# A change to a kernel

A Trainium2 kernel in Tile. Each change is traced through the code before it is run; then its result is given, and at the end why.

## The inputs

From the reference program:

~~~python
kernel_name = 'mk_adaln_d2_jaxref_r8_508d01'
~~~

The reference program's inputs, by name, type and shape:

~~~text
L0_attn_x: float32 [32, 256, 128]
L0_attn_Wq: float32 [128, 128]
L0_attn_bq: float32 [128]
L0_attn_Wk: float32 [128, 128]
L0_attn_bk: float32 [128]
L0_attn_Wv: float32 [128, 128]
L0_attn_bv: float32 [128]
L0_attn_Wo: float32 [128, 128]
L0_attn_bo: float32 [128]
L0_attn_slopes: float32 [16]
L0_ffn_router_weight: float32 [128, 16]
L0_ffn_gate_up_proj: float32 [16, 128, 128]
L0_ffn_gate_up_proj_bias: float32 [16, 128]
L0_ffn_down_proj: float32 [16, 64, 128]
L0_ffn_down_proj_bias: float32 [16, 128]
L0_c: float32 [32, 128]
L0_wmod: float32 [128, 768]
L1_attn_W_query: float32 [16, 128, 8]
L1_attn_W_key: float32 [16, 128, 8]
L1_attn_W_val: float32 [16, 128, 8]
L1_attn_W_out: float32 [16, 8, 128]
L1_ffn_router_w: float32 [16, 128]
L1_ffn_Wg: float32 [16, 128, 64]
L1_ffn_Wu: float32 [16, 128, 64]
L1_ffn_Wd: float32 [16, 64, 128]
L1_ffn_Sg: float32 [128, 256]
L1_ffn_Su: float32 [128, 256]
L1_ffn_Sd: float32 [256, 128]
L1_ffn_shared_gate_w: float32 [128, 1]
L1_c: float32 [32, 128]
L1_wmod: float32 [128, 768]
~~~

## The kernel

This version passes the check below. Parts that the changes do not touch are left out, as marked.

~~~python
import math
from contextlib import ExitStack
import concourse.bass as bass
import concourse.tile as tile
from concourse import mybir
from concourse.masks import make_identity
from concourse._compat import with_exitstack
F32 = mybir.dt.float32
U32 = mybir.dt.uint32
I32 = mybir.dt.int32
AF = mybir.ActivationFunctionType
ALU = mybir.AluOpType
AX = mybir.AxisListType
PSUM = bass.MemoryType.PSUM
B, S, D = 32, 256, 128
H, HD = 16, 8
E, FI, FS = 16, 64, 256
EPS = 1e-5
P = 128
CB = 2
CT = CB * S
NT = CT // P
NCHUNK = B // CB
NQ = S // P
G, J, R = 2, 8, 16
ST, A, W = 4, 2, 32
R_ROW, R_COL = HD, HD + 1
# ... lines 28 to 34 stand in the diff
        self.first, self.end = GROUPS[k]
        self.l = self.first // NCHUNK
        self.tokens = (self.end - self.first) * CT
        self.stride = self.tokens + P
        self.rows = E * self.stride + P
        self.tiles = 2 * self.tokens // P + E
        self.batches = self.tiles // NT
        self.gathered = self.l == 0
HR = D + 2
H_W, H_ID = D, D + 1
NOWHERE = 4 * B * S
TILES = 2 * 8 * CT // P + E
V_BQ, V_BK, V_SQ, V_SK, V_KONE, V_QONE, V_BO, V_BG, V_BU, V_SG = 0, 2, 4, 6, 8, 9, 10, 11, 19, 27
NVEC = 28
@with_exitstack
def two_layers(
# ... lines 51 to 76 left out
    wd1: bass.AP,
# ... lines 78 to 81 left out
):
    nc = tc.nc
    scale = 1.0 / math.sqrt(HD)
    const = ctx.enter_context(tc.tile_pool(name="const", bufs=1))
    def loaded(name, src, shape, eng=None):
        t = const.tile(shape, F32, tag=name, name=name)
        (eng or nc.sync).dma_start(t, src)
        return t
    xs = []
    def load_x(c):
        t = const.tile([P, NT, D], F32, tag=f"x{c}", name=f"x{c}")
        nc.sync.dma_start(t, x[c * CB : (c + 1) * CB].rearrange("b (t p) f -> p (b t) f", p=P))
        xs.append(t)
    load_x(0)
    vec = loaded("vec", vecs, [P, NVEC], nc.scalar)
    wq = [loaded("wq0", wq0, [P, G * P])]
    wk = [loaded("wk0", wk0, [P, G * P])]
# ... lines 99 to 102 left out
    groups = [Group(k) for k in range(len(GROUPS))]
    for c in range(1, NCHUNK):
        load_x(c)
    wq.append(loaded("wq1", wq1, [P, G * P]))
    wk.append(loaded("wk1", wk1, [P, G * P]))
    wv.append(loaded("wv1", wv1, [P, D]))
    wo.append(loaded("wo1", wo1, [P, D]))
    wr1g = const.tile([P, E + 1], F32, tag="wr1g", name="wr1g")
    nc.sync.dma_start(wr1g[:, :E], wr1)
    wr.append(wr1g)
    sg = loaded("sg1", sg1, [P, FS])
    su = loaded("su1", su1, [P, FS])
    sd = loaded("sd1", sd1, [P, 2, D])
    dram = ctx.enter_context(tc.tile_pool(name="dram", bufs=1, space=bass.MemoryType.DRAM))
    hs = [dram.tile([g.rows, HR], F32, tag=f"hs{g.k}", name=f"hs{g.k}") for g in groups]
    ys = [
# ... lines 119 to 121 left out
        for g in groups
    ]
    rows = [dram.tile([B, 7 * D], F32, tag=f"rows{l}", name=f"rows{l}") for l in range(2)]
    bgt = dram.tile([E, 2, FI], F32, tag="bgt", name="bgt")
    ident = const.tile([P, P], F32, tag="ident", name="ident")
    make_identity(nc, ident)
# ... lines 128 to 130 left out
    pos = passing.enter_context(tc.tile_pool(name="pass", bufs=1)).tile([P, S], F32, tag="pos", name="pos")
    nc.gpsimd.iota(pos, [[1, S]], base=0, channel_multiplier=0, allow_small_or_imprecise_dtypes=True)
    iota_e = const.tile([P, NT, E], F32, tag="iota_e", name="iota_e")
    nc.gpsimd.iota(iota_e, [[0, NT], [1, E]], base=0, channel_multiplier=0, allow_small_or_imprecise_dtypes=True)
    vaug = []
    for i in range(2):
        t = const.tile([P, NT, G * ST, A, W], F32, tag=f"vaug{i}", name=f"vaug{i}")
        nc.gpsimd.memset(t, 0.0)
        for a in range(A):
            nc.gpsimd.memset(t[:, :, :, a, a * R + HD : a * R + HD + 1], 1.0)
        vaug.append(t)
    mpad = []
    for i in range(2):
        t = const.tile([P, G, NQ, J, R], F32, tag=f"mpad{i}", name=f"mpad{i}")
        nc.gpsimd.memset(t, 0.0)
        mpad.append(t)
    bqs = const.tile([P, G], F32, tag="bqs", name="bqs")
    nc.vector.tensor_scalar(
        bqs, vec[:, V_BQ : V_BQ + G], scale, vec[:, V_QONE : V_QONE + 1], ALU.mult, ALU.add
    )
    masks = const.tile([P, A], F32, tag="masks", name="masks")
# ... lines 152 to 155 left out
    nc.vector.tensor_scalar(kones, masks, vec[:, V_KONE : V_KONE + 1], None, ALU.mult)
    chosen = const.tile([P, NCHUNK, NT, 2], F32, tag="chosen", name="chosen")
    rowed = const.tile([P, NCHUNK, 2, NT], F32, tag="rowed", name="rowed")
    kadd = const.tile([P, G, S], F32, tag="kadd", name="kadd")
    for g in range(G):
        nc.vector.tensor_scalar(
            kadd[:, g, :], pos, vec[:, V_SK + g : V_SK + g + 1], vec[:, V_BK + g : V_BK + g + 1], ALU.mult, ALU.add
# ... lines 163 to 165 left out
    part = const.tile([P, 1], F32, tag="part", name="part")
    nc.gpsimd.iota(part, [[0, 1]], base=0, channel_multiplier=1, allow_small_or_imprecise_dtypes=True)
    below = const.tile([P, P], F32, tag="below", name="below")
    nc.vector.tensor_scalar(below, pos[:, :P], part, None, ALU.is_gt)
    ebase = {}
    for s_ in sorted({g.stride for g in groups}):
        ebase[s_] = const.tile([P, NT, E], F32, tag=f"ebase{s_}", name=f"ebase{s_}")
        nc.vector.tensor_scalar(ebase[s_], iota_e, float(s_), None, ALU.mult)
    ids = const.tile([P, TILES // 2, 2], U32, tag="ids", name="ids")
    nc.gpsimd.iota(ids, [[2 * P, TILES // 2], [1, 2]], base=0, channel_multiplier=2)
    empty = const.tile([P, HR], F32, tag="empty", name="empty")
    nc.gpsimd.memset(empty, 0.0)
    nc.gpsimd.iota(empty.bitcast(U32)[:, H_ID:], [[0, 1]], base=NOWHERE, channel_multiplier=0)
    for g in groups:
        nc.sync.dma_start(hs[g.k][E * g.stride :, :], empty)
    tile0 = const.tile([E, TILES], F32, tag="tile0", name="tile0")
    nc.gpsimd.iota(tile0, [[P, TILES]], base=0, channel_multiplier=0, allow_small_or_imprecise_dtypes=True)
    upto = const.tile([E, E], F32, tag="upto", name="upto")
    nc.vector.tensor_scalar(upto, pos[:E, :E], part[:E], None, ALU.is_ge)
    nc.vector.tensor_copy(wr1g[:, E : E + 1], vec[:, V_SG : V_SG + 1])
    aT = const.tile([FI + 1, NT, P], F32, tag="aT", name="aT")
    nc.gpsimd.memset(aT[FI : FI + 1], 2.0)
    passing.close()
    mods, acts, wms = [], [], []
    with tc.tile_pool(name="mod", bufs=2) as mp, tc.tile_pool(name="modp", bufs=2, space=PSUM) as mpp:
        def finished(m, l, shape):
            for k in (1, 4):
                nc.vector.tensor_scalar(m[:, k, :], m[:, k, :], 1.0, None, ALU.add)
            for k in (2, 5):
                sgn = mp.tile(list(shape), F32, tag="sgn", name=f"sgn{l}_{k}")
                nc.vector.tensor_scalar(sgn, m[:, k, :], 0.0, 2.0, ALU.is_ge, ALU.mult)
                neg = mp.tile(list(shape), F32, tag="neg", name=f"neg{l}_{k}")
                nc.vector.tensor_scalar(neg, m[:, k, :], -1.0, 0.25, ALU.mult, ALU.max)
                mag = mp.tile(list(shape), F32, tag="mag", name=f"mag{l}_{k}")
                nc.vector.tensor_tensor(mag, m[:, k, :], neg, ALU.max)
                nc.vector.scalar_tensor_tensor(m[:, k, :], sgn, -1.0, mag, ALU.add, ALU.mult)
        for l in range(2):
# ... lines 203 to 207 left out
            nc.scalar.activation(sig, ct, AF.Tanh, scale=0.5)
            act = mp.tile([P, B], F32, tag="silu", name=f"silu{l}")
            nc.vector.tensor_scalar(sig, sig, 0.5, 0.5, ALU.mult, ALU.add)
            nc.vector.tensor_tensor(act, ct, sig, ALU.mult)
            acts.append(act)
            wms.append(wm)
# ... lines 214 to 221 left out
            mods.append(m)
        wide_ = mp.tile([P, 2, B], F32, tag="wide", name="wide")
        nc.vector.tensor_copy(wide_[:, 0, :], bvc.to_broadcast([P, B]))
        nc.vector.tensor_copy(wide_[:, 1, :], vec[:, V_BO : V_BO + 1].to_broadcast([P, B]))
        bop = mpp.tile([B, D], F32, tag="bop", name="bop")
        nc.tensor.matmul(bop, wide_[:, 0, :], wo[0], start=True, stop=False)
        nc.tensor.matmul(bop, wide_[:, 1, :], ident, start=False, stop=True)
        for l in range(2):
            ps = [mpp.tile([B, 3, D], F32, tag="rps", name=f"rps{l}_{n}") for n in range(2)]
# ... lines 231 to 238 left out
            if l == 0:
                nc.vector.tensor_tensor(r[:, 6, :], r[:, 2, :], bop, ALU.mult)
# ... lines 241 to 244 left out
        nc.tensor.transpose(bt, vec[:, V_BG : V_BG + 2 * NPAIR], ident)
        bts = mp.tile([2 * NPAIR, P], F32, tag="bts", name="bts")
        nc.scalar.copy(bts, bt)
        for n in range(2):
            for a_ in range(2):
                nc.scalar.dma_start(
                    bgt.rearrange("(q a) n i -> a n q i", a=2)[a_, n],
                    bts[n * NPAIR : (n + 1) * NPAIR, a_ * FI : (a_ + 1) * FI],
                )
    scattered = [[] for _ in groups]
    returned = [[] for _ in groups]
    def apart(ins, group, kept):
        tc.declare_no_dep(ins.ins, group=group, reason="rows of their own")
        tc.add_to_no_dep_group(group, ins.ins)
        kept.append(ins.ins)
    def behind(ins, kept):
        for k in kept:
            tc.add_manual_dep(
                ins.ins,
                k.name,
                mybir.DependencyInfo(mybir.DependencyClass.Sync, mybir.DependencyReason.DATA),
                reason="reads rows of any of them",
            )
    def per_seq(t, i):
        return t[:, i * S : (i + 1) * S]
    def of_seq(t):
        return t.rearrange("p (i n) d -> p i n d", i=CB)
    def wide_row(r):
        return r.unsqueeze(2).to_broadcast([P, CB, NT // CB, D])
# ... lines 274 to 280 stand in the diff
    small = ctx.enter_context(tc.tile_pool(name="small", bufs=2))
    expp = ctx.enter_context(tc.tile_pool(name="expp", bufs=4))
    psc = ctx.enter_context(tc.tile_pool(name="psc", bufs=1, space=PSUM))
    ppv = ctx.enter_context(tc.tile_pool(name="ppv", bufs=1, space=PSUM))
    mm = ctx.enter_context(tc.tile_pool(name="pmm", bufs=1, space=PSUM))
    pe_ = ctx.enter_context(tc.tile_pool(name="pex", bufs=1, space=PSUM))
    ctx.enter_context(
        tc.manual_schedule(engines={et.PE, et.Activation, et.DVE, et.Pool, et.SP})
    )
    qas, kas, krs, q2s, exs, pvs, cus, ctxs = {}, {}, {}, {}, {}, {}, {}, {}
    xns, hTs, cxs, ps, routes, sts, zts = {}, {}, {}, {}, {}, {}, {}
    gbs, bcs, wogs, hrows, places, slots, yts, cnts = {}, {}, {}, {}, {}, {}, {}, {}
    def unit(t):
        b, w = divmod(t, 4)
        C, w2 = divmod(b, CB * G)
        return C, w2 // G, w2 % G, w // 2, w % 2
    NU = CHUNKS * CB * G * 4
    AHEAD = 10
    def single(name):
        return mm.tile([P, CT], F32, tag="mm", name=name)
    def stats(C, ab, n):
        l, c = where(C)
        u = f"_{ab}{C}"
        if n == 0:
            st = small.tile([P, NT, 6], F32, tag=f"st{ab}", name=f"st{u}")
            mv = small.tile([P, NT, 2], F32, tag=f"mv{ab}", name=f"mv{u}")
            sts[C, ab] = st, mv
        st, mv = sts[C, ab]
        for t in range(2 * n, 2 * n + 2):
            nc.vector.bn_stats(st[:, t, :], xs[c][:, t, :])
            nc.vector.bn_aggr(mv[:, t, :], st[:, t, :])
        if n == 1:
            ve = small.tile([P, NT], F32, tag=f"ve{ab}", name=f"ve{u}")
            nc.vector.tensor_scalar(ve, mv[:, :, 1], EPS, None, ALU.add)
            sts[C, ab] = ve, mv
    def power(C, ab):
        ve, mv = sts[C, ab]
        rstd = small.tile([P, NT], F32, tag=f"rstd{ab}", name=f"rstd_{ab}{C}")
        nc.gpsimd.tensor_tensor(rstd, ve, mhalf, ALU.pow)
        sts[C, ab] = rstd, mv
    def offset(C, ab):
        rstd, mv = sts[C, ab]
        off = small.tile([P, NT], F32, tag=f"off{ab}", name=f"off_{ab}{C}")
        nc.vector.scalar_tensor_tensor(off, mv[:, :, 0], -1.0, rstd, ALU.mult, ALU.mult)
        sts[C, ab] = off, rstd
    def norm(C, ab, n):
        l, c = where(C)
        u = f"_{ab}{C}"
        if n == 0:
            xns[C, ab] = once.tile([P, NT, D], F32, tag=f"xn{ab}", name=f"xn{u}")
        off, rstd = sts[C, ab]
        for t in range(2 * n, 2 * n + 2):
            nc.scalar.activation(
                xns[C, ab][:, t, :],
                xs[c][:, t, :],
                AF.Identity,
                bias=off[:, t : t + 1],
                scale=rstd[:, t : t + 1],
            )
    def turned(xn, u):
        p = single(f"xnT{u}")
        for t in range(NT):
            nc.tensor.transpose(p[:, t * P : (t + 1) * P], xn(t), ident)
# ... lines 344 to 346 left out
    def mod_a(C):
        l, c = where(C)
        hTs[C] = once.tile([P, CT], F32, tag="hT", name=f"hT_a{C}")
        for i in range(CB):
            b = c * CB + i
            nc.scalar.activation(
                per_seq(hTs[C], i),
# ... lines 354 to 356 left out
                scale=mods[l][:, 1, b : b + 1],
            )
    def fetch_rows(C):
        l, c = where(C)
        bcs[C] = work.tile([P, CB, 3, D], F32, tag="bc", name=f"bc_{C}")
        nc.sync.dma_start(
            bcs[C].rearrange("p i k d -> p i (k d)"),
            rows[l][c * CB : (c + 1) * CB, 2 * D : 5 * D].partition_broadcast(P),
        )
        if l == 0:
            gbs[C] = once.tile([P, CB, D], F32, tag="gb", name=f"gb_{C}")
            nc.sync.dma_start(
                gbs[C], rows[l][c * CB : (c + 1) * CB, 6 * D :].partition_broadcast(P)
            )
    def add_bias(C):
        l, c = where(C)
        if l == 0:
            nc.vector.tensor_tensor(
                of_seq(xs[c]), of_seq(xs[c]), wide_row(gbs[C]), ALU.add
            )
    def gate_wo(C):
        l, c = where(C)
        wogs[C] = once.tile([P, CB, D], F32, tag="wog", name=f"wog_{C}")
        nc.gpsimd.tensor_tensor(
            wogs[C], wo[l].unsqueeze(1).to_broadcast([P, CB, D]), bcs[C][:, :, 0, :], ALU.mult
        )
    def h_rows(C):
        xn = xns[C, "b"]
        nc.gpsimd.tensor_tensor(of_seq(xn), of_seq(xn), wide_row(bcs[C][:, :, 2, :]), ALU.mult)
        hrows[C] = work.tile([P, NT, 2, HR], F32, tag="hrow", name=f"hrow_{C}")
        nc.gpsimd.tensor_tensor(
            hrows[C][:, :, 0, :D].rearrange("p (i n) d -> p i n d", i=CB),
            of_seq(xn),
            wide_row(bcs[C][:, :, 1, :]),
# ... lines 391 to 403 stand in the diff
        lp = mm.tile([P, NT, E + l], F32, tag="mm", name=f"lp_{C}")
        for t in range(NT):
            nc.tensor.matmul(
                lp[:, t, :], hTs[C, "b"][:, t * P : (t + 1) * P], wr[l], start=True, stop=True
# ... lines 408 to 414 stand in the diff
        val = small.tile([P, NT, E], F32, tag="val", name=f"val{u}")
        m8 = small.tile([P, NT, 8], F32, tag="m8", name=f"m8{u}")
        i8 = small.tile([P, NT, 8], U32, tag="i8", name=f"i8{u}")
        ix = chosen[:, c] if l == 0 else small.tile([P, NT, 2], F32, tag="ix", name=f"ix{u}")
        def two(t):
            nc.vector.max(m8[:, t, :], val[:, t, :])
            nc.vector.max_index(i8[:, t, :], m8[:, t, :], val[:, t, :])
        if l == 0:
            nc.vector.tensor_copy(val, lp)
            yield
            two(0)
            yield
            two(1)
            two(2)
            yield
            two(3)
            d = small.tile([P, NT, 2], F32, tag="d", name=f"d{u}")
            nc.vector.tensor_tensor(
                d, m8[:, :, 0:2], m8[:, :, 0:1].to_broadcast([P, NT, 2]), ALU.subtract
            )
            top = small.tile([P, NT, 2], F32, tag="top", name=f"top{u}")
            nc.scalar.activation(top, d, AF.Exp)
        else:
            lg = small.tile([P, NT, E + 1], F32, tag="lg", name=f"lg{u}")
            nc.vector.tensor_copy(lg, lp)
            yield
            mx = small.tile([P, NT, 1], F32, tag="mx", name=f"mx{u}")
            nc.vector.tensor_reduce(mx[:, :, 0], lg[:, :, :E], AX.X, ALU.max)
            df = small.tile([P, NT, E], F32, tag="df", name=f"df{u}")
            nc.vector.tensor_tensor(df, lg[:, :, :E], mx.to_broadcast([P, NT, E]), ALU.subtract)
            ex = small.tile([P, NT, E], F32, tag="exr", name=f"exr{u}")
            nc.scalar.activation(ex, df, AF.Exp)
            zt = small.tile([P, NT, 1], F32, tag="zt", name=f"zt{u}")
            nc.scalar.activation(zt, lg[:, :, E : E + 1], AF.Tanh, scale=0.5)
            yield
            zts[C] = small.tile([P, NT, 1], F32, tag="z", bufs=4, name=f"z{u}")
            nc.vector.tensor_scalar(zts[C], zt, 1.0, 0.25, ALU.add, ALU.mult)
            sm = small.tile([P, NT, 1], F32, tag="sm", name=f"sm{u}")
            nc.vector.tensor_reduce(sm[:, :, 0], ex, AX.X, ALU.add)
            nc.vector.reciprocal(sm, sm)
            nc.vector.tensor_tensor(val, ex, sm.to_broadcast([P, NT, E]), ALU.mult)
            two(0)
            yield
# ... lines 458 to 460 left out
            top = m8
        nc.vector.tensor_copy(ix, i8[:, :, 0:2])
        yield
        rs = small.tile([P, NT, 1], F32, tag="rs", name=f"rs{u}")
        nc.vector.tensor_tensor(rs, top[:, :, 0:1], top[:, :, 1:2], ALU.add)
        nc.vector.reciprocal(rs, rs)
        nc.vector.scalar_tensor_tensor(
            hrows[C][:, :, :, H_W], top[:, :, 0:2], 0.5, rs.to_broadcast([P, NT, 2]), ALU.mult, ALU.mult
        )
        oh = small.tile([P, 2, NT, E], F32, tag="oh", name=f"oh{u}")
        for n in range(2):
            nc.vector.tensor_tensor(
                oh[:, n], iota_e, ix[:, :, n : n + 1].to_broadcast([P, NT, E]), ALU.is_equal
# ... lines 474 to 479 stand in the diff
            nc.gpsimd.memset(cnt[:, 0, :], 0.0)
        else:
            nc.gpsimd.tensor_copy(cnt[:, 0, :], cnts[C - 1][:, NT, :])
        for t in range(NT):
            nc.gpsimd.tensor_tensor(cnt[:, t + 1, :], cnt[:, t, :], both[:, t, :], ALU.add)
        cnts[C] = cnt
# ... lines 486 to 502 stand in the diff
        nc.vector.tensor_reduce(sf, oh, AX.X, ALU.add)
# ... lines 504 to 509 stand in the diff
            out=hs[g.k],
            out_offset=bass.IndirectOffsetOnAxis(ap=slots[C][:, k, t : t + 1], axis=0),
            in_=hrows[C][:, t, k, :],
            in_offset=None,
            bounds_check=g.rows - 1,
# ... lines 515 to 523 stand in the diff
        return gr
    shifts, gslots = {}, {}
    def y_slots(X):
        C = X - NCHUNK
        if C < 0:
            return
        oh = small.tile([P, 2, NT, E], F32, tag="oh2", bufs=1, name=f"oh2_{C}")
        for n in range(2):
            nc.vector.tensor_tensor(
                oh[:, n],
                iota_e,
                chosen[:, C, :, n : n + 1].to_broadcast([P, NT, E]),
                ALU.is_equal,
            )
        nc.vector.tensor_tensor(
            oh,
            oh,
            shifts[group_of(C).k].unsqueeze(1).unsqueeze(1).to_broadcast([P, 2, NT, E]),
            ALU.mult,
        )
        sh = small.tile([P, 2, NT], F32, tag="sh", name=f"sh_{C}")
        nc.vector.tensor_reduce(sh, oh, AX.X, ALU.add)
        gslots[C] = small.tile([P, 2, NT], U32, tag="gslot", name=f"gslot_{C}")
        nc.vector.tensor_tensor(gslots[C], sh, rowed[:, C], ALU.add)
    def y_gather(X, k):
        C = X - NCHUNK
# ... lines 550 to 552 left out
        if k == 0:
            yts[C] = work.tile([P, NT, D], F32, tag="y", name=f"yt{C}"), gate_rows(C)
        for t in range(NT):
            ins = nc.gpsimd.indirect_dma_start(
                out=yts[C][0][:, t, :],
                out_offset=None,
                in_=ys[g.k],
                in_offset=bass.IndirectOffsetOnAxis(ap=gslots[C][:, k, t : t + 1], axis=0),
                compute_op=ALU.add if k else ALU.bypass,
            )
            if k == 0 and t == 0:
                behind(ins, returned[g.k])
            yield
# ... lines 566 to 572 stand in the diff
                ys[g.k][r0 : r0 + 2 * CT, :].rearrange("(t p k) d -> k p t d", p=P, k=2)[k],
# ... lines 574 to 583 stand in the diff
        nc.vector.tensor_tensor(of_seq(y), of_seq(y), wide_row(gr), ALU.mult)
        nc.vector.tensor_tensor(xs[c], y, xs[c], ALU.add)
    gathers = {}
    def y_load(X, n):
        if X < NCHUNK:
            return
        if n == 0:
            gathers[X] = [y_gather(X, k) for k in range(2)]
        for _ in range(2):
            next(gathers[X][n // 2])
    def y_add(X):
        if X >= NCHUNK:
            y_added(X - NCHUNK)
    def proj_q(C, g):
        l, c = where(C)
        ps["q", C, g] = single(f"qp_{C}_{g}")
        nc.tensor.matmul(
            ps["q", C, g], wq[l][:, g * P : (g + 1) * P], hTs[C], start=True, stop=True
        )
    def keep_q(C, g):
        l, c = where(C)
        if g == 0:
            qas[C] = work.tile([P, G, CT], F32, tag="qa", name=f"qa_{C}")
        to, of = qas[C][:, g, :], ps["q", C, g]
        if l == 0:
            nc.scalar.activation(to, of, AF.Identity, bias=bqs[:, g : g + 1], scale=scale)
        else:
            nc.scalar.mul(to, of, scale)
    def proj_k(C, g):
        l, c = where(C)
        ps["k", C, g] = single(f"kp_{C}_{g}")
        nc.tensor.matmul(
            ps["k", C, g], wk[l][:, g * P : (g + 1) * P], hTs[C], start=True, stop=True
        )
    def mask_k(C, g, of):
        for a in range(A):
            nc.scalar.activation(
# ... lines 621 to 624 left out
                scale=masks[:, a : a + 1],
            )
    def keep_k(C, g):
        l, c = where(C)
        if g == 0:
            kas[C] = work.tile([P, A, G, CT], F32, tag="ka", name=f"ka_{C}")
        of = ps["k", C, g]
# ... lines 632 to 634 left out
        krs[C, g] = once.tile([P, CT], F32, tag="kr", name=f"kr_{C}_{g}")
        nc.vector.tensor_tensor(
            krs[C, g].rearrange("p (i s) -> p i s", i=CB),
            of.rearrange("p (i s) -> p i s", i=CB),
            kadd[:, g : g + 1, :].to_broadcast([P, CB, S]),
            ALU.add,
        )
    def keep_k2(C, g):
        if where(C)[0] == 0:
            mask_k(C, g, krs[C, g])
    def proj_v(C):
        l, c = where(C)
        vp = mm.tile([P, NT, D], F32, tag="mm", name=f"vp_{C}")
        for t in range(NT):
            nc.tensor.matmul(
                vp[:, t, :], hTs[C][:, t * P : (t + 1) * P], wv[l], start=True, stop=True
            )
        ps["v", C] = vp
    def keep_v(C):
        for a in range(A):
            nc.scalar.copy(
                vaug[C % 2][:, :, :, a, a * R : a * R + HD],
                ps["v", C].rearrange("p t (g a d) -> p t g a d", a=A, d=HD)[:, :, :, a, :],
            )
    def copy_pv(C, i):
        cus[C, i] = once.tile([P, G, S], F32, tag="cu", name=f"cu_{C}_{i}")
        nc.scalar.copy(cus[C, i], pvs[C, i])
    def turn_pv(C, i):
        tp = mm.tile([P, NQ * G * J, R], F32, tag="mm", name=f"tp_{C}_{i}")
        for n in range(NQ):
            for g in range(G):
                m = (n * G + g) * J
                nc.tensor.transpose(
                    tp[:, m : m + J, :].rearrange("p j r -> p (j r)"),
                    cus[C, i][:, g, n * P : (n + 1) * P],
                    ident,
                )
        ps["tp", C, i] = tp
    def divide(C, i):
        tp = ps["tp", C, i]
        rec = small.tile([P, NQ * G * J, 1], F32, tag="rec", name=f"rec_{C}_{i}")
        nc.vector.reciprocal(rec, tp[:, :, HD : HD + 1])
        cx = once.tile([P, NQ * G * J, HD], F32, tag="cx", name=f"cx_{C}_{i}")
        nc.vector.tensor_tensor(cx, tp[:, :, 0:HD], rec.to_broadcast([P, NQ * G * J, HD]), ALU.mult)
        cxs[C, i] = cx
    def turn_ctx(C, i):
        ps["c", C, i] = single(f"cT_{C}_{i}")
        for n in range(NQ):
            nc.tensor.transpose(
                ps["c", C, i][:, n * P : (n + 1) * P],
                cxs[C, i][:, n * G * J : (n + 1) * G * J].rearrange("p g d -> p (g d)"),
                ident,
            )
    def keep_ctx(C, i):
        if i == 0:
            ctxs[C] = once.tile([P, CT], F32, tag="ctxT", name=f"ctxT_{C}")
        nc.scalar.copy(per_seq(ctxs[C], i), ps["c", C, i][:, :S])
    def proj_o(C):
        ps["y", C] = mm.tile([P, NT, D], F32, tag="mm", name=f"y_{C}")
        for t in range(NT):
            nc.tensor.matmul(
                ps["y", C][:, t, :],
                ctxs[C][:, t * P : (t + 1) * P],
                wogs[C][:, t * CB // NT, :],
# ... lines 699 to 714 left out
    def shift_q(C, i):
        q2 = work.tile([P, G, S], F32, tag="q2", name=f"q2_{C}_{i}")
# ... lines 717 to 777 left out
        C = t // 16 + dc
        if 0 <= C < CHUNKS:
            what(C, *rest)
    def pair(kind, name):
        return psc.tile([P, 2, NQ * S], F32, tag=f"sc{kind}", name=name)
    def maxima_parts(t):
        C, i, s, a, half = unit(t)
# ... lines 785 to 797 left out
        def after():
            to = mpad[i][:, s, :, 4 * half + a : 4 * half + a + 3 : 2, R_ROW]
# ... lines 800 to 808 left out
        C, i, s, a, half = unit(t)
# ... lines 810 to 828 left out
    def values(t, n):
        C, i, s, a, _ = unit(t)
        if s == 0 and a == 0 and n == 0:
            pvs[C, i] = ppv.tile([P, G, S], F32, tag="pv", name=f"pv_{C}_{i}")
# ... lines 833 to 841 left out
    def bank(n, name):
        return pe_.tile([P, CT], F32, tag=f"e{n}", name=name)
# ... lines 844 to 851 left out
    weights = {}
# ... lines 853 to 868 left out
        weights[l] = wgu.rearrange("p e n -> p (e n)"), wdd.rearrange("p e d -> p (e d)")
    tables = {}
    def table_jobs(g):
# ... lines 872 to 876 left out
        end = once.tile([E, 1], F32, tag="end", name=f"end{k}")
# ... lines 878 to 914 left out
        def looked_up(p):
# ... lines 916 to 923 left out
            if g.gathered:
                shifts[k] = small.tile([P, E], F32, tag="shift", name=f"shift{k}")
# ... lines 926 to 928 left out
        return [
            (f"count{k}", count, counted),
            (f"add{k}", add_up, added_up),
            (f"look{k}", look_up, looked_up),
        ]
    hl, es, bgs, xTs, gus, acs, yps, yws, pst, mids = {}, {}, {}, {}, {}, {}, {}, {}, {}, {}
    def load(g, b):
        k = g.k
        hl[k, b] = work.tile([P, NT, HR], F32, tag="hl", bufs=5, name=f"hl{k}_{b}")
        for q, v in enumerate(held(tables[k][:, 1, b * NT : (b + 1) * NT], et.SP, g.rows - P)):
            ins = nc.sync.dma_start(hl[k, b][:, q, :], hs[k][bass.ds(v, P), :])
            if b == 0 and q == 0:
                behind(ins, scattered[k])
    def load_bias(g, b):
        k = g.k
        if g.l == 0:
            bgs[k, b] = once.tile([1, NT, 2 * FI], F32, tag="bg", name=f"bg{k}_{b}")
            flat = bgt.rearrange("e n i -> (e n i)").rearrange("(o f) -> o f", o=1)
            for q, v in enumerate(held(tables[k][:, 0, b * NT : (b + 1) * NT], et.SP, (E - 1) * P)):
                nc.sync.dma_start(bgs[k, b][:, q, :], flat[:, bass.ds(v, P)])
    def turn(g, b):
        k = g.k
        es[k, b] = held(tables[k][:, 0, b * NT : (b + 1) * NT], et.PE, (E - 1) * P)
        p = bank("a", f"t{k}_{b}").rearrange("p (q n) -> p q n", q=NT)
        for q in range(NT):
            nc.tensor.transpose(p[:, q, :], hl[k, b][:, q, :D], ident)
        pst[k, b] = p
    def keep_turned(g, b):
        k = g.k
        xTs[k, b] = once.tile([P, NT, P], F32, tag="xT", name=f"xT{k}_{b}")
        nc.scalar.copy(xTs[k, b], pst[k, b])
    def up(g, b):
        k = g.k
        p = bank("a", f"gu{k}_{b}")
# ... lines 963 to 967 left out
        for q in range(NT):
            nc.tensor.matmul(
                gus[k, b][:, q, :],
                xTs[k, b][:, q, :],
                weights[g.l][0][:, bass.ds(es[k, b][q], P)],
# ... lines 973 to 975 left out
    def act_1(g, b):
        k = g.k
        gate, upv = gus[k, b][:, :, :FI], gus[k, b][:, :, FI:]
        s = once.tile([P, NT, FI], F32, tag="s", name=f"s{k}_{b}")
        a_ = once.tile([P, NT, FI], F32, tag="a", name=f"a{k}_{b}")
        acs[k, b] = a_
        if g.l == 0:
            g1 = once.tile([P, NT, FI], F32, tag="g1", name=f"g1{k}_{b}")
            nc.vector.tensor_scalar(g1, gate, LIMIT, None, ALU.min)
            nc.vector.tensor_scalar(a_, upv, LIMIT, -LIMIT, ALU.min, ALU.max)
            mids[k, b] = s, g1
        else:
            nc.scalar.activation(s, gate, AF.Tanh, scale=0.5)
            nc.vector.scalar_tensor_tensor(a_, s, 1.0, gate, ALU.add, ALU.mult)
            nc.vector.tensor_tensor(a_, upv, a_, ALU.mult)
    def act_1b(g, b):
        if g.l == 0:
            s, g1 = mids[g.k, b]
            nc.scalar.activation(s, g1, AF.Tanh, scale=ALPHA / 2)
    def act_2(g, b):
        if g.l == 0:
            k = g.k
            s, g1 = mids[k, b]
            nc.vector.scalar_tensor_tensor(g1, s, 1.0, g1, ALU.add, ALU.mult)
            nc.vector.scalar_tensor_tensor(acs[k, b], acs[k, b], 1.0, g1, ALU.add, ALU.mult)
    def turn_act(g, b):
        k = g.k
        p = bank("b", f"aT{k}_{b}").rearrange("p (q n) -> p q n", q=NT)
        for q in range(NT):
            nc.tensor.transpose(p[:FI, q, :], acs[k, b][:, q, :], ident)
        pst["a", k, b] = p
    def keep_act(g, b):
        nc.scalar.copy(aT[:FI], pst["a", g.k, b][:FI])
    def down(g, b):
        k = g.k
        kk = FI + 1 - g.l
        yps[k, b] = bank("b", f"y{k}_{b}").rearrange("p (q n) -> p q n", q=NT)
        for q in range(NT):
            nc.tensor.matmul(
                yps[k, b][:, q, :],
                aT[:kk, q, :],
                weights[g.l][1][:kk, bass.ds(es[k, b][q], P)],
# ... lines 1018 to 1020 left out
    def weigh(g, b):
        k = g.k
        yws[k, b] = work.tile([P, NT, D], F32, tag="yw", bufs=3, name=f"yw{k}_{b}")
        nc.vector.tensor_tensor(
            yws[k, b], yps[k, b], hl[k, b][:, :, H_W : H_W + 1].to_broadcast([P, NT, D]), ALU.mult
        )
    def give(g, b, q):
        k = g.k
        ins = nc.gpsimd.indirect_dma_start(
            out=ys[k],
            out_offset=bass.IndirectOffsetOnAxis(
                ap=hl[k, b].bitcast(U32)[:, q, H_ID : H_ID + 1], axis=0
            ),
            in_=yws[k, b][:, q, :],
            in_offset=None,
            bounds_check=2 * g.tokens - 1,
            oob_is_err=False,
        )
        apart(ins, f"give{k}", returned[k])
    def put(g, b):
        k = g.k
        ins = nc.sync.dma_start(
# ... lines 1043 to 1048 stand in the diff
        hT = hTs[C, "b"]
        def gate_job(n):
            def pe(p):
                nc.tensor.matmul(p, sg[:, n * P : (n + 1) * P], hT, start=True, stop=True)
            def others(p):
                sas[C, n] = a_ = work.tile([P, CT], F32, tag="sa", name=f"sa{C}_{n}")
                nc.scalar.activation(a_, p, AF.Tanh, scale=0.5)
                nc.vector.scalar_tensor_tensor(a_, a_, 1.0, p, ALU.add, ALU.mult)
            return (f"sg{C}_{n}", pe, others)
        def up_job(n):
            def pe(p):
                nc.tensor.matmul(p, su[:, n * P : (n + 1) * P], hT, start=True, stop=True)
            def others(p):
                nc.vector.tensor_tensor(sas[C, n], p, sas[C, n], ALU.mult)
                if n == 1:
                    sgr[C] = once.tile([P, CB, D], F32, tag="gb", name=f"sgr{C}")
                    nc.sync.dma_start(
                        sgr[C],
                        rows[l][c * CB : (c + 1) * CB, 5 * D : 6 * D].partition_broadcast(P),
                    )
            return (f"su{C}_{n}", pe, others)
        def down_pe(p):
            so = p.rearrange("p (t d) -> p t d", t=NT)
            for t in range(NT):
                for n in range(2):
                    nc.tensor.matmul(
                        so[:, t, :],
                        sas[C, n][:, t * P : (t + 1) * P],
                        sd[:, n, :],
# ... lines 1078 to 1080 left out
        def down_others(p):
            so = p.rearrange("p (t d) -> p t d", t=NT)
            o = work.tile([P, NT, D], F32, tag="sa", name=f"so_{C}")
            for t in range(NT):
                nc.vector.scalar_tensor_tensor(
                    o[:, t, :],
                    so[:, t, :],
                    zts[C][:, t, :],
                    sgr[C][:, t * CB // NT, :],
                    ALU.mult,
                    ALU.mult,
                )
            return lambda: nc.vector.tensor_tensor(xs[c], o, xs[c], ALU.add)
        return [gate_job(0), up_job(0), gate_job(1), up_job(1), (f"so{C}", down_pe, down_others)]
# ... lines 1095 to 1123 stand in the diff
            assert done[g.k] < 16 * (g.first + NCHUNK - 3) + 13, (g.k, done[g.k])
    last_of_0 = max(done[g.k] for g in groups if g.l == 0)
    plan(20, early, fetch_weights, 0)
    plan(last_of_0 + 1, early, fetch_weights, 1)
    def store(C):
        nc.sync.dma_start(
            out[(C - NCHUNK) * CB : (C - NCHUNK + 1) * CB].rearrange("b (t p) f -> p (b t) f", p=P),
            xs[C - NCHUNK],
        )
    END = 0
    out_from = 0
    for g in groups:
        if g.l == 0:
            continue
        out_from = max(out_from, done[g.k] + 1)
# ... lines 1139 to 1148 stand in the diff
        for n in range(2):
            stats(C, "a", n)
        power(C, "a")
        offset(C, "a")
        if C == 0:
            for n in range(2):
                norm(C, "a", n)
            turn_a(C)
            mod_a(C)
            for g_ in range(G):
                proj_k(C, g_)
                keep_k(C, g_)
                proj_q(C, g_)
# ... lines 1162 to 1165 left out
    for t in range(-AHEAD, END):
        place = t % 16
        m2, after2 = weigh_parts(t) if 0 <= t < NU else ([], None)
        m1, after1 = maxima_parts(t + AHEAD) if t + AHEAD < NU else ([], None)
# ... lines 1170 to 1172 left out
        if place in on_pe_mid:
            do(t, *on_pe_mid[place])
        then = [others(p) for others, p in after_job]
        after_job.clear()
        for f, args in early.get(t, ()):
            f(*args)
        for stage in on_others[place]:
# ... lines 1180 to 1186 left out
        for f in then:
            if f:
                f()
        for stage in on_others_late.get(place, ()):
            if t < 0 and stage[0] is offset and t // 16 + stage[1] == 1:
                continue
            do(t, *stage)
        for f, args in behind_.get(t, ()):
            f(*args)
        if 2 <= t <= NU + 1:
            values(t // 2 * 2 - 1, t % 2)
        if place in on_pe and not (t < 0 and on_pe[place][0] is proj_v):
            do(t, *on_pe[place])
# ... lines 1200 to 1214 stand in the diff
    f = {k: np.asarray(v) for k, v in d.items()}
    c = np.ascontiguousarray
    def heads(w):
        o = np.zeros((w.shape[0], G, J, R), np.float32)
        o[..., :HD] = w.reshape(w.shape[0], G, J, HD)
        return o.reshape(w.shape[0], G * P)
    def rows(v):
        return heads(v[None]).reshape(G, P).T
    def at(r, v):
        o = np.zeros((J, R, G), np.float32)
        o[:, r, :] = np.broadcast_to(v, (H,)).reshape(G, J).T
        return o.reshape(P, G)
    def down(w):
        return c(w.reshape(NPAIR, 2 * FI, D).transpose(1, 0, 2)).reshape(P, NPAIR * D)
# ... lines 1229 to 1231 left out
    vec[:, V_BQ : V_BQ + G] = rows(f["L0_attn_bq"])
    vec[:, V_BK : V_BK + G] = rows(f["L0_attn_bk"])
    vec[:, V_SQ : V_SQ + G] = at(R_ROW, f["L0_attn_slopes"])
    vec[:, V_SK : V_SK + G] = at(R_COL, f["L0_attn_slopes"])
    vec[:, V_KONE] = at(R_ROW, np.float32(1))[:, 0]
    vec[:, V_QONE] = at(R_COL, np.float32(1))[:, 0]
# ... lines 1238 to 1242 left out
    sel = np.zeros((NPAIR, 2, FI, E), np.float32)
# ... lines 1244 to 1246 left out
    gu = f["L0_ffn_gate_up_proj"]
    return {
# ... lines 1249 to 1261 left out
        "wg0": wide(gu[:, :, ::2]),
        "wu0": wide(gu[:, :, 1::2]),
        "wd0": down(f["L0_ffn_down_proj"]),
# ... lines 1265 to 1272 left out
        "wd1": down(f["L1_ffn_Wd"]),
# ... lines 1274 to 1277 left out
def kernel(**inputs):
# ... lines 1279 to 1289 left out
    args["out"] = nc.dram_tensor("out_0_dram", (B, S, D), F32, kind="ExternalOutput").ap()
# ... lines 1291 to 1294 left out
~~~

## The check

Each version is built for the chip and then run in the instruction-level simulator with its race detector on. The run must end, and the outputs must be finite and agree with the reference within bounds. A version can fail by a data race, a semaphore race, a deadlock, NaN or inf, wrong values, a read of memory that it has not written, or a refusal by the build. The simulator fills memory that was never written with NaN and refuses most reads of bytes that still belong to an earlier tile. Tile gives a tile its slot at its first write; tiles of one tag take their slots in the order in which the code first writes them, while other ready work may be reordered; a deadlock over slots is found when the kernel is built. The race detector takes semaphore waits and drains, with what follows from them, as order. Queue order serves between TensorE's matmuls and transposes, except in the row-tile case below; on another engine it does not order a compute instruction's write after an earlier compute instruction's read, whatever the distance. It also counts as data races, when nothing orders them, two engines on one PSUM bank and 32-partition quadrant, reads included; two matmuls from different row tiles of one tiling mode into one bank and quadrant; and two Pool instructions in which different Q7 cores both read or both write the same 16 partitions, the cores being counted from each operand's start partition. A wait on an engine's compute instruction covers its earlier compute instructions. Most reads of SBUF or PSUM bytes last written under another tensor's name are refused, padding included.

## Change 1, to the kernel above

~~~diff
--- before.py
+++ after.py
@@ -28,7 +28,8 @@
 NPAIR = E // 2
 ALPHA, LIMIT = 1.702, 7.0
 CHUNKS = 2 * NCHUNK
-GROUPS = ((0, 8), (8, 16), (16, 24), (24, 29), (29, 32))
+GROUPS = ((0, 8), (8, 16), (16, 24), (24, 29), (29, 31))
+LAST = CHUNKS - 1
 class Group:
     def __init__(self, k):
         self.k = k
@@ -274,7 +275,7 @@
     def where(C):
         return divmod(C, NCHUNK)
     def group_of(C):
-        return next(g for g in groups if g.first <= C < g.end)
+        return next((g for g in groups if g.first <= C < g.end), None)
     et = mybir.EngineType
     work = ctx.enter_context(tc.tile_pool(name="work", bufs=2))
     once = ctx.enter_context(tc.tile_pool(name="once", bufs=1))
@@ -391,13 +392,19 @@
             ALU.add,
         )
     def h_twice(C):
+        if C == LAST:
+            return
         at = (C - group_of(C).first) * NT
         nc.vector.tensor_copy(hrows[C].bitcast(U32)[:, :, :, H_ID], ids[:, at : at + NT, :])
         nc.scalar.copy(hrows[C][:, :, 1, :D], hrows[C][:, :, 0, :D])
     def turn_b(C):
         ps["tb", C] = turned(lambda t: hrows[C][:, t, 0, :D], f"_b{C}")
     def keep_h(C):
-        hTs[C, "b"] = work.tile([P, CT], F32, tag="hTb", name=f"hT_b{C}")
+        hTs[C, "b"] = (
+            once.tile([P, CT], F32, tag="kr", name=f"hT_b{C}")
+            if C == LAST - 1
+            else work.tile([P, CT], F32, tag="hTb", name=f"hT_b{C}")
+        )
         nc.scalar.copy(hTs[C, "b"], ps["tb", C])
     def logits(C):
         l, c = where(C)
@@ -408,7 +415,9 @@
             )
         routes[C] = router(lp, C)
     def route(C):
-        next(routes[C])
+        if C != LAST:
+            next(routes[C])
+    everyone = []
     def router(lp, C):
         l, c = where(C)
         u = f"_{C}"
@@ -474,6 +483,19 @@
             )
         yield
         both = small.tile([P, NT, E], F32, tag="both", name=f"both{u}")
+        if C == LAST:
+            every = small.tile([P, NT, E], F32, tag="at", name=f"every{u}")
+            for n, to in enumerate((every, both)):
+                nc.vector.tensor_tensor(
+                    to,
+                    oh[:, n],
+                    hrows[C][:, :, n, H_W : H_W + 1].to_broadcast([P, NT, E]),
+                    ALU.mult,
+                )
+            nc.vector.tensor_tensor(every, every, both, ALU.add)
+            everyone.append(every)
+            yield
+            return
         nc.gpsimd.tensor_tensor(both, oh[:, 0], oh[:, 1], ALU.add)
         cnt = small.tile([P, NT + 1, E], F32, tag="cnt", bufs=3, name=f"cnt{u}")
         if C == group_of(C).first:
@@ -486,17 +508,23 @@
         places[C] = oh, both
         yield
     def rank(C):
+        if C == LAST:
+            return
         rk = mm.tile([P, NT, E], F32, tag="mm", name=f"rk_{C}")
         oh, both = places[C]
         nc.tensor.matmul(rk, below, both, start=True, stop=False)
         nc.tensor.matmul(rk, ones, cnts[C][:, :NT, :], start=False, stop=True)
         ps["rk", C] = rk
     def slot_1(C):
+        if C == LAST:
+            return
         at = small.tile([P, NT, E], F32, tag="at", name=f"at_{C}")
         nc.vector.tensor_tensor(at, ps["rk", C], ebase[group_of(C).stride], ALU.add)
         oh, _ = places[C]
         nc.gpsimd.tensor_tensor(oh, oh, at.unsqueeze(1).to_broadcast([P, 2, NT, E]), ALU.mult)
     def slot_2(C):
+        if C == LAST:
+            return
         oh, _ = places[C]
         l, c = where(C)
         sf = rowed[:, c] if l == 0 else small.tile([P, 2, NT], F32, tag="sf", name=f"sf_{C}")
@@ -504,6 +532,8 @@
         slots[C] = small.tile([P, 2, NT], U32, tag="slot", name=f"slot_{C}")
         nc.vector.tensor_copy(slots[C], sf)
     def scatter(C, n):
+        if C == LAST:
+            return
         t, k = divmod(n, 2)
         g = group_of(C)
         ins = nc.gpsimd.indirect_dma_start(
@@ -515,9 +545,9 @@
             oob_is_err=False,
         )
         apart(ins, f"scatter{g.k}", scattered[g.k])
-    def gate_rows(C):
-        l, c = where(C)
-        gr = once.tile([P, CB, D], F32, tag="yg", name=f"yg{C}")
+    def gate_rows(C, tag="yg"):
+        l, c = where(C)
+        gr = once.tile([P, CB, D], F32, tag=tag, name=f"yg{C}")
         nc.sync.dma_start(
             gr, rows[l][c * CB : (c + 1) * CB, 5 * D : 6 * D].partition_broadcast(P)
         )
@@ -566,7 +596,12 @@
     def y_fetch(C):
         g = group_of(C)
         r0 = 2 * (C - g.first) * CT
-        y = [work.tile([P, NT, D], F32, tag="y", name=f"yt{C}_{k}") for k in range(2)]
+        if g is groups[-1]:
+            y = work.tile([P, A, G, CT], F32, tag="ka", name=f"yt{C}").rearrange(
+                "p a g (t d) -> (a g) p t d", d=D
+            )[:2]
+        else:
+            y = [work.tile([P, NT, D], F32, tag="y", name=f"yt{C}_{k}") for k in range(2)]
         for k in range(2):
             ins = nc.sync.dma_start(
                 y[k],
@@ -574,10 +609,11 @@
             )
             if k == 0:
                 behind(ins, returned[g.k])
-        yts[C] = y[0], gate_rows(C), y[1]
+        yts[C] = y[0], gate_rows(C, "wog" if C == LAST - 1 else "yg"), y[1]
     def y_summed(C):
         y, gr, y1 = yts[C]
-        nc.gpsimd.tensor_tensor(y, y, y1, ALU.add)
+        eng = nc.vector if C >= GROUPS[-2][0] else nc.gpsimd
+        eng.tensor_tensor(y, y, y1, ALU.add)
     def y_added(C):
         l, c = where(C)
         y, gr = yts[C][:2]
@@ -1043,6 +1079,78 @@
             ys[k][b * CT : (b + 1) * CT, :].rearrange("(q p) d -> p q d", p=P), yws[k, b]
         )
         returned[k].append(ins.ins)
+    sums, dn_ps, dn_as, dn_aT, dn_pt = [], {}, {}, {}, {}
+    UNITS = [(t, part) for t in range(NT) for part in (0, 1, 2)]
+    def pairs_weights():
+        t = work.tile([P, G, CT], F32, tag="qa", name="wpairs")
+        t = t.rearrange("p g (q d) -> p (g q) d", d=D)
+        nc.sync.dma_start(t, wd1.rearrange("p (q d) -> p q d", d=D))
+        sums.append(t)
+    def dense_gates():
+        sums.append(gate_rows(LAST, "gb"))
+        sums.append(ppv.tile([P, G, S], F32, tag="pv", name="ysum").rearrange("p g (t d) -> p (g t) d", d=D))
+    def dense_up(n):
+        t, part = UNITS[n]
+        dn_ps[n] = p = pair(n % 2, f"du{n}")
+        hT = hTs[LAST, "b"][:, t * P : (t + 1) * P]
+        if part < 2:
+            for q in range(2):
+                at = (2 * part + q) * CT
+                nc.tensor.matmul(
+                    p[:, q, :], hT, weights[1][0][:, at : at + CT], start=True, stop=True
+                )
+        else:
+            for q, w in enumerate((sg, su)):
+                nc.tensor.matmul(p[:, 0, q * FS : (q + 1) * FS], hT, w, start=True, stop=True)
+    def dense_act(n):
+        t, part = UNITS[n]
+        p = dn_ps[n]
+        s = once.tile([P, G, S], F32, tag="cu", name=f"ds{n}").rearrange("p g s -> p (g s)")
+        a_ = work.tile([P, G, S], F32, tag="q2", name=f"da{n}").rearrange("p g s -> p (g s)")
+        dn_as[n] = a_
+        if part < 2:
+            gu = p.rearrange("p k (e n i) -> p (k e) n i", n=2, i=FI)
+            gate, upv = gu[:, :, 0, :], gu[:, :, 1, :]
+            s, a_ = (v.rearrange("p (e i) -> p e i", i=FI) for v in (s, a_))
+            w = everyone[0][:, t, 8 * part : 8 * part + 8].unsqueeze(2).to_broadcast([P, 8, FI])
+        else:
+            gate, upv = p[:, 0, :FS], p[:, 0, FS:]
+            s, a_ = s[:, :FS], a_[:, :FS]
+            w = zts[LAST][:, t, :].to_broadcast([P, FS])
+        nc.scalar.activation(s, gate, AF.Tanh, scale=0.5)
+        nc.vector.scalar_tensor_tensor(a_, s, 1.0, gate, ALU.add, ALU.mult)
+        nc.vector.tensor_tensor(a_, upv, a_, ALU.mult)
+        nc.vector.tensor_tensor(a_, a_, w, ALU.mult)
+    def dense_turn(n):
+        m = 4 if UNITS[n][1] < 2 else 2
+        dn_pt[n] = single(f"dt{n}")
+        for q in range(m):
+            nc.tensor.transpose(
+                dn_pt[n][:, q * P : (q + 1) * P], dn_as[n][:, q * P : (q + 1) * P], ident
+            )
+    def dense_keep(n):
+        m = 4 if UNITS[n][1] < 2 else 2
+        dn_aT[n] = once.tile([P, CT], F32, tag=("ctxT", "hT")[n % 2], name=f"dT{n}")
+        nc.scalar.copy(dn_aT[n][:, : m * P], dn_pt[n][:, : m * P])
+    def dense_down(n):
+        t, part = UNITS[n]
+        w = sums[0][:, 4 * part : 4 * part + 4, :] if part < 2 else sd
+        m = 4 if part < 2 else 2
+        for q in range(m):
+            nc.tensor.matmul(
+                sums[2][:, t, :],
+                dn_aT[n][:, q * P : (q + 1) * P],
+                w[:, q, :],
+                start=(part == 0 and q == 0),
+                stop=(part == 2 and q == m - 1),
+            )
+    def dense_add(t):
+        l, c = where(LAST)
+        y = work.tile([P, NT, D], F32, tag="yw", bufs=3, name=f"dy{t}")[:, 0, :]
+        nc.vector.tensor_tensor(y, sums[2][:, t, :], sums[1][:, t * CB // NT, :], ALU.mult)
+        nc.vector.tensor_tensor(xs[c][:, t, :], y, xs[c][:, t, :], ALU.add)
+        i, n = divmod(t, NT // CB)
+        nc.sync.dma_start(out[c * CB + i, n * P : (n + 1) * P, :], xs[c][:, t, :])
     sas, sgr = {}, {}
     def shared_jobs(C):
         l, c = where(C)
@@ -1095,29 +1203,37 @@
     early, behind_, late = {}, {}, {}
     def plan(at, where_, f, *args):
         where_.setdefault(at, []).append((f, args))
-    done = {}
+    done, starts = {}, {}
     free_from = 0
     for g in groups:
-        base = max(16 * (g.end + 1) + 11, free_from)
-        base += (1 - base) % 3
+        base = max(16 * (g.end + 1) + (11 if g.k < 3 else 12), free_from)
+        if g.k < 3:
+            base += (1 - base) % 3
+        starts[g.k] = base
         for b in range(g.batches):
-            s0 = base + 3 * (b + b // 3 if g.k == 2 else b)
-            plan(s0 - (5 if b else 2), early, load, g, b)
+            if g.k < 3:
+                s0 = base + 3 * (b + b // 3 if g.k == 2 else b)
+                plan(s0 - (5 if b else 2), early, load, g, b)
+                back, end_ = 4, 6
+            else:
+                s0 = base + 2 * b
+                plan(s0 - (3 if b else 2), early, load, g, b)
+                back, end_ = 3, 5
             plan(s0 - 1, early, load_bias, g, b)
             plan(s0, late, turn, g, b)
             plan(s0 + 1, early, keep_turned, g, b)
             plan(s0 + 1, late, up, g, b)
             plan(s0 + 2, early, act_1, g, b)
             plan(s0 + 2, behind_, act_1b, g, b)
-            plan(s0 + 4, early, act_2, g, b)
-            plan(s0 + 4, late, turn_act, g, b)
-            plan(s0 + 5, early, keep_act, g, b)
-            plan(s0 + 5, late, down, g, b)
-            plan(s0 + 6, early, weigh, g, b)
+            plan(s0 + back, early, act_2, g, b)
+            plan(s0 + back, late, turn_act, g, b)
+            plan(s0 + back + 1, early, keep_act, g, b)
+            plan(s0 + back + 1, late, down, g, b)
+            plan(s0 + end_, early, weigh, g, b)
             if g.gathered:
-                plan(s0 + 6, behind_, put, g, b)
+                plan(s0 + end_, behind_, put, g, b)
             for q in range(0 if g.gathered else NT):
-                plan(s0 + (6, 7, 7, 8)[q], behind_, give, g, b, q)
+                plan(s0 + end_ + ((0, 1, 1, 2) if g.k < 3 else (0, 0, 1, 1))[q], behind_, give, g, b, q)
         free_from = s0 + 3
         done[g.k] = s0 + (6 if g.gathered else 8)
         if g.l == 0:
@@ -1139,10 +1255,28 @@
         for C in range(g.first, g.end):
             plan(out_from, behind_, y_fetch, C)
             plan(out_from + 2, behind_, y_summed, C)
-            plan(out_from + 3, behind_, y_added, C)
-            plan(out_from + 4, behind_, store, C)
+            plan(out_from + 2 if C >= GROUPS[-2][0] else out_from + 3, behind_, y_added, C)
+            plan(out_from + 3 if C >= GROUPS[-2][0] else out_from + 4, behind_, store, C)
             END = max(END, out_from + 5)
-            out_from += 2 if C >= GROUPS[-2][0] else 4
+            out_from += 1 if g is groups[-1] else 3 if C >= GROUPS[-2][0] else 4
+    plan(16 * LAST + 2, early, pairs_weights)
+    D0 = 16 * (LAST + 1) + 13
+    plan(D0 - 1, behind_, dense_gates)
+    for n in range(len(UNITS) + 2):
+        if n >= 2:
+            plan(D0 + n, late, dense_down, n - 2)
+            if UNITS[n - 2][1] == 2:
+                plan(D0 + n + 1, early, dense_add, UNITS[n - 2][0])
+        if n < len(UNITS):
+            plan(D0 + n, late, dense_up, n)
+            plan(D0 + n + 1, early, dense_act, n)
+        if 1 <= n <= len(UNITS):
+            plan(D0 + n, late, dense_turn, n - 1)
+            plan(D0 + n + 1, early, dense_keep, n - 1)
+    END = max(END, D0 + len(UNITS) + 4)
+    for at, n in ((D0, 1), (D0 + 1, 4)):
+        early.setdefault(at, [])[:0] = [(lambda: [next(routes[LAST]) for _ in range(n_)], ()) for n_ in (n,)]
+    plan(D0, behind_, lambda: next(routes[LAST]))
     jobs = []
     after_job = []
     for C in range(2):
@@ -1200,15 +1334,18 @@
         for g in groups:
             if t == 16 * (g.end + 1) + 1:
                 jobs[:0] = table_jobs(g)
-        if place == 12 and NCHUNK <= t // 16 - 1 < CHUNKS:
+        if place == 12 and NCHUNK <= t // 16 - 1 < LAST:
             jobs.extend(shared_jobs(t // 16 - 1))
         for f, args in late.get(t, ()):
             f(*args)
-        if t % 3 == 0 and jobs:
-            name, pe, others = jobs.pop(0)
-            p = bank("a", name)
-            pe(p)
-            after_job.append((others, p))
+        if jobs and (t >= NU or (t < starts[3] and t % 3 == 0)):
+            for n in range(2 if t >= NU else 1):
+                if n == 1 and not (jobs and name[:2] == "sg" and jobs[0][0][:2] == "su"):
+                    break
+                name, pe, others = jobs.pop(0)
+                p = pair((t + n) % 2, name)[:, 0, :] if t >= NU else bank("a", name)
+                pe(p)
+                after_job.append((others, p))
     assert not jobs and not after_job
 def _laid_out(d):
     import numpy as np
~~~

### Trace

1. Hunks in order.
- `GROUPS` ends at (29,31), `LAST` = 31; `group_of` may return None.
- `h_twice`, `rank`, `slot_1`, `slot_2`, `scatter` return for 31; `route` skips 31.
- `keep_h(30)` takes tag "kr" in `once` (bufs 1).
- `router(31)` builds `every` (tag "at") and `both`.
- `gate_rows` gains a tag; `y_fetch` uses "ka" for the last group and "wog" for C = 30; `y_summed` moves to VectorE for C >= 24.
- New dense path for chunk 31: tags "qa", "gb", "pv", "sc0/1", "cu", "q2", "mm", "ctxT", "hT", "yw".
- Groups 3 and 4 run at cadence 2; output planning changes.
- Shared jobs stop at 30; jobs at t >= NU use `pair`.

2. Numbers. NU = 32·2·2·4 = 512. D0 = 16·32+13 = 525. Group 0: base 155→157, 20 batches, last s0 214. Group 1: 283, last 340. Group 2: 411→412, s0 = 412+3(19+6) = 487, `free_from` 490, done 495. Group 3: max(16·30+12 = 492, 490) = 492; tiles 2·2560/128+16 = 56, 14 batches, last s0 518, done 526, `free_from` 521. Group 4: 16·32+12 = 524; tiles 32, 8 batches, last s0 538, done 546.

3. Job gating. Jobs pop when `t >= NU or (t < starts[3] and t % 3 == 0)`, so none pop from 492 to 511. Are group 3's tables built in time? `table_jobs` goes to the front at t = 481 and pops at 483, 486, 489; `looked_up` runs at 490 just before `early`, where `load(g3,0)` stands at s0−2 = 490. In time. Group 4: inserted at 513, popped at 513, 514, 515 (a "count" name breaks the second pop); first load at 522.

4. Shared jobs. Chunk C is queued at 16(C+1)+12: 28 at 476, 29 at 492, 30 at 508. Five jobs arrive per 16 steps against 16/3 pops. Chunk 27 (460) pops at 462 to 474. Chunk 28 pops sg0 at 477, su0 at 480; the tables take 483 to 489; sg1, su1, so of chunk 28 are held until 512. Then 512: sg28_1+su28_1; 513–515 tables; 516 so28; 517–519 chunk 29; 520–522 chunk 30.

5. Does "hTb" (bufs 2) deadlock under that delay? hT_b28 is read until 512, hT_b29 until 518. hT_b30 is moved to "kr", whose last other users are k projections of chunk 31, which precede chunk 31's attention (496–511). hT_b31 needs hT_b28's slot. `logits(31)` must have run before 525, and `shared_jobs(C)` at 16(C+1)+12 needs `zts[C]`, so `keep_h(C)` lies about 16(C+1) plus a place; for 31 that is 512 plus a place. The place table is left out. With su28_1 at step 512, any later place frees the slot, which matches the purpose of the "kr" move. The same estimate puts `keep_h(30)` at 496 plus a place; whether kr_31 is done by then rests on the left-out table.

6. "z" has bufs 4: zts 28, 29, 30, 31 are four live tiles at most, and 28 is released at 517. "sa" keeps its order: sa0, sa1, then `so`, whose writer reads PSUM after `down_pe` has read both. "gb": sgr28 written 513, read 517; sgr29 519/520; sgr30 522/523; `dense_gates` at 524 follows.

7. Router of chunk 31. Layer 1 yields: after `lg`, after `zt`, after `two(0)`, possibly in lines 458–460 (left out), after `ix`, after `oh`, after `every`. The calls are 1 (early 525) + 1 (behind 525) + 4 (early 526) = 6. The visible yields number six. A yield in the hidden lines would leave `everyone` empty and break tracing at `dense_act(0)`. Layer 0 has three yields before `ix` (after copy, two(0), two(2)); both layers share the `route` places, so layer 1 has three there also, all visible. Six calls end on the yield after `everyone.append`. The lambdas bind `n_` through the comprehension's own cell, one per list, and are inserted ahead of `dense_act(0)` at 526. `lp_31` holds "mm" until 525; the next "mm" tile is `dense_turn(0)` at late 526.

8. Who writes `hrows[31][:, :, n, H_W]`? The `scalar_tensor_tensor` before `oh`, for both n. Half 1's `:D` and `H_ID` stay unwritten, and nothing reads them since `scatter` returns. `every` holds 0.5·weight per chosen expert, matching the (tanh+1)·gate·up = 2·silu·up of `dense_act`; `zts` = (tanh+1)·0.25 = sigmoid/2 likewise.

9. `dense_up`. `pair` is [P,2,512], two banks. `weights[1][0]` is indexed by e·128 in `up`, so 512 columns are four experts; `at` runs 0, 512, 1024, 1536 of 2048. `gu` gives eight experts as gate then up, as in `act_1`. Part 2 writes two 256-column halves of bank 0, each start and stop, nothing accumulated. `dense_act` reads one PSUM tensor per VectorE instruction. `pairs_weights` loads wd1 as [P,8,128], pair q with 2·FI rows, matching `down(w)` and the transposed 128-column blocks of `a_`. It is written at 498 in "qa": qa_30's readers end no later than chunk 30's attention, near 495, and no qa follows 31.

10. `ysum` accumulation. The view is [P,4,128]: t = 0,1 in g = 0, t = 2,3 in g = 1; 2·256 fp32 = 2 KiB, one bank. The Trainium skill, PSUM — Partial Sum Buffer, states that a first matmul clears the bits of the whole bank, not the data. Groups run in sequence: t = 0 at 527–529, t = 1 starts at 530, so no open group loses its bits. `dense_add(0)` is traced early at 530, before `dense_down(3)` late at 530; both touch one tile, and Tile serialises two engines on one bank within a tensor.

11. Slots in the dense loop. Step D0+n: down(n−2), up(n), turn(n−1) late; act(n), keep(n−1) early next step. dT(n−1) is written at D0+n+1 and read late that step; the tags alternate. "sc(n%2)" is read one step after writing. "yw" keeps bufs 3: dy is released at once; yw(b) is written at s0+5, given by s0+6, next at s0+7.

12. Cadence 2, banks. ea: turn s0 late, keep s0+1 early, up s0+1 late, act_1 s0+2 early, next turn s0+2 late. eb: turn_act s0+3, keep_act s0+4 early, down s0+4 late, weigh s0+5 early, next turn_act s0+5 late. "a": act_2(b) at s0+3, turn_act s0+3 late, act_1(b+1) s0+4. Group 2 to 3: act_1(g3,0) at 494 follows turn_act at 491; down(g2) at 492, weigh 493, turn_act(g3,0) 495. "hl": held s0−3 to s0+6, load b+5 at s0+7, five slots suffice. Group 4 follows at 524 with weigh(g3) at 523.

13. Outputs. Group 2 from 496 in fours: chunk 23 stores at 528. Group 3 from 528 in threes: fetch, sum and add at +2, next fetch at +3 frees both "y" slots and "yg". All shared adds are done by 523. Group 4: 547 and 548; two "ka" tiles in two slots, "yg" for 29 and "wog" for 30. The rearrange puts `(a g)` first, and `y[k]` gives [P,4,128] again; whether slicing `[:2]` on such a view is accepted is builder behaviour not printed. END = 553. Chunk 31 stores per tile in `dense_add`.

14. Weighing. No printed line gives a certain fault. Open points are the left-out place table for "kr" and "hTb" (deadlock) and the unusual rearranged view (refusal). The riskiest new access is `dense_add` reading the `ysum` bank beside the next group's matmul, closed by both lying in the single tile `sums[2]` with `dense_add` traced first. The forecast is a pass.

Verdict before the run: it passes the check (chance of passing: 62 in 100).

### Result

The version passed the check. It also gave the right result on a Trainium2 chip.

## Why change 1 passed

A near version deadlocked:

~~~text
DeadlockException: Deadlock detected!
Tile hT_b30_21993 (needed by I-21994, InstTensorCopy from kernel.py::404) is waiting for a slot of tag 'hTb' of pool 'work' (bufs=2); all of that tag's slots are held by hT_b28_20238, hT_b29_21066.
Tile hl3_11_22166 (needed by I-22176, InstDMACopy from kernel.py::971) is waiting for a slot of tag 'hl' of pool 'work' (bufs=5); all of that tag's slots are held by hl3_10_22049, hl3_6_21604, hl3_7_21714, hl3_8_21831, hl3_9_21935.
If the tiles on a line above must be live at the same time, raise bufs= for their tag or give some of them another tag.
  line 1424, in kernel: with _tile.TileContext(nc) as tc:
~~~

From that version to this one:

~~~diff
--- before.py
+++ after.py
@@ -401,5 +401,9 @@
         ps["tb", C] = turned(lambda t: hrows[C][:, t, 0, :D], f"_b{C}")
     def keep_h(C):
-        hTs[C, "b"] = work.tile([P, CT], F32, tag="hTb", name=f"hT_b{C}")
+        hTs[C, "b"] = (
+            once.tile([P, CT], F32, tag="kr", name=f"hT_b{C}")
+            if C == LAST - 1
+            else work.tile([P, CT], F32, tag="hTb", name=f"hT_b{C}")
+        )
         nc.scalar.copy(hTs[C, "b"], ps["tb", C])
     def logits(C):
@@ -1102,5 +1106,5 @@
         t, part = UNITS[n]
         p = dn_ps[n]
-        s = once.tile([P, CT], F32, tag="kr", name=f"ds{n}")
+        s = once.tile([P, G, S], F32, tag="cu", name=f"ds{n}").rearrange("p g s -> p (g s)")
         a_ = work.tile([P, G, S], F32, tag="q2", name=f"da{n}").rearrange("p g s -> p (g s)")
         dn_as[n] = a_
~~~

The weak place is tag "hTb" in `work` (bufs=2). The new gate `t >= NU or (t < starts[3] and t % 3 == 0)` pops no job from `starts[3]` = 492 to 511. Four shared jobs of chunk 28 therefore wait and pop from 512 to 517, and those of chunk 29 start at 518. Their gate and up jobs read `hTs[C, "b"]`, so hT_b28 and hT_b29 hold both slots while `keep_h(30)` is traced.

The rule comes from the message: a tile needs a free slot of its tag at its first write. ScalarE is under `tc.manual_schedule`, so a waiting copy holds up later ScalarE work. The near version shows this: hT_b30 (I-21994) waits on "hTb", held by hT_b28 and hT_b29. The "hl" line is likely a consequence, since group 3's batches need ScalarE copies queued behind it or TensorE matmuls queued behind `logits(30)`, which reads hT_b30. That deadlock was found at the build, so no program reached a chip.

The line `once.tile([P, CT], F32, tag="kr", ...) if C == LAST - 1` keeps hT_b30 out of "hTb". hT_b31 then takes hT_b28's slot once su28_1 has run at 516.

The second hunk moves `ds{n}` from "kr" to "cu", clear of hT_b30. The last shared job pops at 523 and `dense_act(0)` comes at 526, so it may not be needed (not run).

The trace in hindsight. The forecast was right. Step 5 decided it: it found "hTb" held by chunks 28 and 29 and closed it with the move to "kr", the same tiles the near version's message names. Step 4 is false in its counts. It missed the backlog left by group 2's table jobs, which pop at 402, 405 and 408. Chunk 27 pops at 465 to 477, and chunk 28 pops only sg0, at 480, before the pause. After the pause come su28_0 at 512, the tables at 513 to 515, sg28_1 with su28_1 at 516, so28 at 517, chunk 29 at 518 to 520 and chunk 30 at 521 to 523. The error carries into later steps. In step 5, hT_b28 is read until 516 and hT_b29 until 519, so not every place after 512 finds the slot free for hT_b31. In step 6, zts 28 is released at 518, and sgr28, sgr29 and sgr30 are written and read at 517/518, 520/521 and 523/524, still ahead of `dense_gates`. In step 13, the last shared add comes at 524. Step 5 also named `zts[C]` as what `shared_jobs(C)` needs when it is queued; the call needs `hTs[C, "b"]`, and only `down_others` reads `zts[C]`. Its claim that chunk 31 uses "kr" is not shown: lines of `keep_k` are left out, and the printed reader `keep_k2` acts in layer 0 only.

Step 5 rested on the left-out place table for `keep_h`. Step 7 inferred the yield count across left-out router lines. Step 13 left the `[:2]` slice of the rearranged "ka" view open.

The pass settles all three: "kr" is free in time for hT_b30, six `next` calls fill `everyone`, and the builder accepts the view. The chip run also gave the right result.

To carry over. When a schedule change postpones the readers of a tile, count the tiles of its tag that are live at each later first write against bufs=, trip by trip near the end of the loop. Check also that a borrowed tag is free of its own users at that step.
